# A change to a kernel

A Trainium2 kernel in Tile for eight cores. Each change is traced through the code before it is run; then its result is given, and at the end why.

## The inputs

From the reference program:

~~~python
kernel_name = 'mk_adj_ffn_d1_adj_r2_6ab273'
~~~

The reference program's inputs, by name, type and shape, before any split over the cores:

~~~text
x: bfloat16 [1354, 256]
adj: bfloat16 [1354, 1354]
L0_gnn_Wq: bfloat16 [256, 256]
L0_gnn_bq: bfloat16 [256]
L0_gnn_Wk: bfloat16 [256, 256]
L0_gnn_bk: bfloat16 [256]
L0_gnn_Wv: bfloat16 [256, 256]
L0_gnn_bv: bfloat16 [256]
L0_ffn_router_w: bfloat16 [256, 8]
L0_ffn_w1: bfloat16 [8, 256, 1024]
L0_ffn_b1: bfloat16 [8, 1024]
L0_ffn_w2: bfloat16 [8, 1024, 256]
L0_ffn_b2: bfloat16 [8, 256]
L0_ffn_gamma: bfloat16 [8, 256]
L0_ffn_beta: bfloat16 [8, 256]
~~~

## The kernel

This version passes the check below.

~~~python
import concourse.bass as bass
from concourse import mybir
from concourse.replica_groups import get_cc_xor_peer_info
AF = mybir.ActivationFunctionType
OP = mybir.AluOpType
AX = mybir.AxisListType
BF = mybir.dt.bfloat16
F32 = mybir.dt.float32
U32 = mybir.dt.uint32
ET = mybir.EngineType
N, D, F, E = 1354, 256, 1024, 8
NT = 11
TC = 170
HB = 85
C = 64
def input_shard_spec():
    return {}
def kernel(tc, ins, outs):
    nc = tc.nc
    with tc.sbuf_pool(name="sb", bufs=1) as sb, tc.psum_pool(name="ps", bufs=1) as ps:
        with tc.manual_schedule(engines={ET.PE, ET.DVE, ET.Activation, ET.Pool, ET.SP}):
            res, every = body(tc, nc, ins, sb, ps)
        gather(tc, nc, res, every, outs[0])
def gather(tc, nc, res, every, out):
    for h in range(2):
        nc.sync.dma_start(out=out[h * HB:(h + 1) * HB, :], in_=res[h][:])
    dup = 8 * TC - N
    with tc.collective(replica_groups=[list(range(8))], shared_outs=[t[:] for t in every], sems=2) as cc:
        for arm in tc.SwitchCoreId([ET.Pool], n=256):
            rank = arm.logical % 8
            if rank:
                to = get_cc_xor_peer_info(arm.logical, rank, node_id_4=arm.node_id_4)
                for h in range(2):
                    cc.remote_dma(every[h][:, rank - 1, :], res[h][:], remote_sem=cc.sems[h],
                                  pid=to.peer_pid, routing_id=to.peer_routing_id, dma_engine_mask=to.peer_dma_mask)
            else:
                inc = sum(get_cc_xor_peer_info(arm.logical + r, r, node_id_4=arm.node_id_4).peer_dma_mask.bit_count()
                          for r in range(1, 8))
                cc.wait_entry_barrier(synchronizes=[])
                for h in range(2):
                    cc.wait_inc(cc.sems[h], inc, acquire=[every[h][:]])
    rows = out[TC:7 * TC, :].rearrange("(r h p) d -> h p r d", h=2, p=HB)
    nc.sync.dma_start(out=rows[0], in_=every[0][:, :6, :])
    nc.scalar.dma_start(out=out[7 * TC:N - HB, :], in_=every[0][dup:, 6, :])
    nc.sync.dma_start(out=rows[1], in_=every[1][:, :6, :])
    nc.scalar.dma_start(out=out[N - HB:, :], in_=every[1][:, 6, :])
def body(tc, nc, ins, sb, ps):
    V, S, G, T = nc.vector, nc.scalar, nc.gpsimd, nc.tensor
    def st(shape, dt=F32, name=None, bufs=1):
        return sb.tile(shape, dt, name=name, tag=name, bufs=bufs)
    nbuf = {"A": 2, "B": 4, "C": 1, "D": 1}
    def pt(tag, dt=F32):
        w = 512 if dt == F32 else 1024
        return ps.tile([128, w], dt, name="ps_" + tag + ("f" if dt == F32 else "h"), tag=tag, bufs=nbuf[tag])
    x_sb = st([128, NT, D], BF, "x_sb")
    adj = st([HB, 2, N], BF, "adj")
    xo = st([HB + 1, 2, D], BF, "xo")
    wq = st([128, 2, D], BF, "wq")
    wk = st([128, 2, D], BF, "wk")
    wv = st([128, 2, D], BF, "wv")
    ones = st([128, 512], BF, "ones")
    V.memset(ones[:], 1.0)
    V.memset(x_sb[64:128, NT - 1, :], 0.0)
    idf = st([128, 128], F32, "idf")
    G.memset(idf[:], 0.0)
    G.affine_select(out=idf[:], in_=idf[:], compare_op=OP.not_equal, fill=1.0, base=0,
                    pattern=[[-1, 128]], channel_multiplier=1)
    def ldx(a, b, eng=nc.sync):
        eng.dma_start(out=x_sb[:, a:b, :], in_=ins["x"][a * 128:b * 128, :].rearrange("(t p) d -> p t d", p=128))
    pid = nc.sync.partition_id()
    start = nc.s_assert_within(pid * TC - (pid // 7) * (8 * TC - N), 0, N - TC,
                               skip_runtime_bounds_check_because="pid is in range(8)")
    ldx(0, 2, S)
    S.dma_start(out=wk[:], in_=ins["L0_gnn_Wk"].rearrange("(t p) d -> p t d", p=128))
    ldx(2, 5, S)
    S.preload_act_table_set("natural_log_exp_and_others")
    nc.sync.dma_start(out=xo[:HB], in_=ins["x"][bass.ds(start, TC), :].rearrange("(h p) d -> p h d", p=HB))
    nc.sync.dma_start(out=wq[:], in_=ins["L0_gnn_Wq"].rearrange("(t p) d -> p t d", p=128))
    ldx(5, 8)
    nc.sync.dma_start(out=adj[:], in_=ins["adj"][bass.ds(start, TC), :].rearrange("(h p) j -> p h j", p=HB))
    ldx(8, 10)
    nc.sync.dma_start(out=x_sb[:N - 1280, 10, :], in_=ins["x"][1280:N, :])
    rw = st([128, 2, E], BF, "rw")
    nc.sync.dma_start(out=rw[:], in_=ins["L0_ffn_router_w"].rearrange("(t p) e -> p t e", p=128))
    rows = st([64, 128], BF, "rows")
    nc.sync.dma_start(out=rows[:], in_=ins["L0_ffn_b1"].rearrange("e (t p) -> (e t) p", p=128))
    nc.sync.dma_start(out=wv[:], in_=ins["L0_gnn_Wv"].rearrange("(t p) d -> p t d", p=128))
    gam = st([E, D], BF, "gam")
    nc.sync.dma_start(out=gam[:], in_=ins["L0_ffn_gamma"][:, :])
    rows2 = st([16, 128], BF, "rows2")
    nc.sync.dma_start(out=rows2[:], in_=ins["L0_ffn_b2"].rearrange("e (t p) -> (e t) p", p=128))
    bet = st([E, D], BF, "bet")
    nc.sync.dma_start(out=bet[:], in_=ins["L0_ffn_beta"][:, :])
    w1, w2 = [], []
    for e in range(E):
        w1.append(st([128, 2, F], BF, f"w1_{e}"))
        w2.append(st([128, 8, D], BF, f"w2_{e}"))
        nc.sync.dma_start(out=w1[e][:], in_=ins["L0_ffn_w1"][e].rearrange("(t p) f -> p t f", p=128))
        nc.sync.dma_start(out=w2[e][:], in_=ins["L0_ffn_w2"][e].rearrange("(t p) d -> p t d", p=128))
    epa = st([128, 1], F32, "epa")
    V.memset(epa[:], 1e-5)
    epb = st([128, 1], F32, "epb")
    V.memset(epb[:], 1e-6)
    onf = st([128, 128], F32, "onf")
    G.memset(onf[:], 1.0)
    idb = st([128, 128], BF, "idb")
    V.tensor_copy(out=idb[:], in_=idf[:])
    id2 = st([HB, HB], BF, "id2")
    V.tensor_scalar(out=id2[:], in0=idf[:HB, :HB], scalar1=2.0, scalar2=None, op0=OP.mult)
    bqc = st([128, 2], BF, "bqc")
    G.dma_start(out=bqc[:], in_=ins["L0_gnn_bq"].rearrange("(t p) -> p t", p=128))
    bvc = st([128, 2], BF, "bvc")
    G.dma_start(out=bvc[:], in_=ins["L0_gnn_bv"].rearrange("(t p) -> p t", p=128))
    for h in range(2):
        G.dma_start(out=xo[HB:HB + 1, h, :], in_=ins["L0_gnn_bv"].rearrange("(o d) -> o d", o=1))
    iax = st([HB + 1, HB], BF, "iax")
    G.affine_select(out=iax[:], in_=idb[:HB + 1, :HB], compare_op=OP.is_ge, fill=1.0, base=HB - 1,
                    pattern=[[0, HB]], channel_multiplier=-1)
    eq = st([128, 4, 128], BF, "eq")
    G.affine_select(out=eq[:], in_=ones[:, :].rearrange("p (q r) -> p q r", q=4), compare_op=OP.is_ge, fill=0.0,
                    base=0, pattern=[[128, 4], [1, 128]], channel_multiplier=-C)
    G.affine_select(out=eq[:], in_=eq[:], compare_op=OP.is_ge, fill=0.0, base=C - 1,
                    pattern=[[-128, 4], [-1, 128]], channel_multiplier=C)
    tri = st([HB, HB], BF, "tri")
    G.affine_select(out=tri[:], in_=ones[:HB, :HB], compare_op=OP.is_ge, fill=0.0, base=0,
                    pattern=[[1, HB]], channel_multiplier=-1)
    ioe = st([HB, E], F32, "ioe")
    G.iota(ioe[:], pattern=[[1, E]], base=0, channel_multiplier=0, allow_small_or_imprecise_dtypes=True)
    iot = st([HB, C, E], BF, "iot")
    G.iota(iot[:], pattern=[[1, C], [0, E]], base=1, channel_multiplier=0, allow_small_or_imprecise_dtypes=True)
    wb = [pt("D")]
    def W(n, cols=512):
        for _ in range(n):
            T.matmul(out=wb[0][:, :cols], lhsT=ones[:, :128], rhs=ones[:, :cols], start=True, stop=True,
                     skip_group_check=True)
    def rstd(o, var, eps):
        S.activation(out=o, in_=var, func=AF.Ln, bias=eps)
        S.activation(out=o, in_=o, func=AF.Exp, scale=-0.5)
    class LN:
        def __init__(self, src, n, parts, name):
            self.src, self.n, self.parts = src, n, parts
            self.bs = st([parts, n, 6], F32, name + "_bs")
            self.mv = st([parts, n, 2], F32, name + "_mv")
            self.rs = st([parts, n], F32, name + "_rs")
            self.nm = st([parts, n], F32, name + "_nm")
        def stat(self, *idx):
            for i in idx:
                V.bn_stats(out=self.bs[:, i, :], in_=self.src[:, i, :])
        def aggr(self, *idx):
            for i in idx or range(self.n):
                V.bn_aggr(out=self.mv[:, i, :], in_=self.bs[:, i, :])
        def stats(self):
            self.stat(*range(self.n))
            self.aggr()
        def rstd(self):
            rstd(self.rs[:], self.mv[:, :, 1], 1e-5)
        def nmr(self):
            G.tensor_tensor(out=self.nm[:], in0=self.mv[:, :, 0], in1=self.rs[:], op=OP.mult)
            G.tensor_scalar(out=self.nm[:], in0=self.nm[:], scalar1=-1.0, scalar2=None, op0=OP.mult)
        def norm(self, eng, out, i):
            if eng == "A":
                S.activation(out=out, in_=self.src[:, i, :], func=AF.Identity, bias=self.nm[:, i:i + 1],
                             scale=self.rs[:, i:i + 1])
            else:
                (V if eng == "V" else G).tensor_scalar(out=out, in0=self.src[:, i, :], scalar1=self.mv[:, i, 0:1],
                                                       scalar2=self.rs[:, i:i + 1], op0=OP.subtract, op1=OP.mult)
    xnT = st([128, 2, N], BF, "xnT")
    lgs = [LN(x_sb[:, 0:4, :], 4, 128, "ln0"), LN(x_sb[:, 4:8, :], 4, 128, "ln1"), LN(x_sb[:, 8:11, :], 3, 128, "ln2")]
    lg0, lg1, lg2 = lgs
    lgo = LN(xo[:HB], 2, HB, "lno")
    xno = st([HB, 2, D], BF, "xno")
    xnoT = st([128, 2, TC], BF, "xnoT")
    dg = [st([128, 128], BF, f"dg{t}") for t in range(NT)]
    def rsj(t):
        return lgs[t // 4].rs[:, t % 4:t % 4 + 1]
    def diag(t, eng):
        if eng == "A":
            S.activation(out=dg[t][:], in_=idb[:], func=AF.Copy, scale=rsj(t))
        else:
            (V if eng == "V" else G).tensor_scalar(out=dg[t][:], in0=idb[:], scalar1=rsj(t), scalar2=None, op0=OP.mult)
    xn = st([128, NT, D], BF, "xn")
    def xnorm(eng, *ts):
        for t in ts:
            lgs[t // 4].norm(eng, xn[:, t, :], t % 4)
    def rows_of(t):
        return min(128, N - t * 128)
    def tr(a, n):
        p = pt("A")
        for i in range(n):
            m = rows_of(a + i)
            for dt in range(2):
                T.matmul(out=p[:, dt * 256 + i * 128:dt * 256 + i * 128 + m],
                         lhsT=x_sb[:m, a + i, dt * 128:(dt + 1) * 128], rhs=dg[a + i][:m, :m], start=True, stop=True)
        return p
    def ev(p, a, n, eng):
        m = min((a + n) * 128, N) - a * 128
        o = xnT[:, :, a * 128:a * 128 + m]
        i = p[:].rearrange("p (t j) -> p t j", t=2)[:, :, :m]
        V.tensor_copy(out=o, in_=i) if eng == "V" else S.copy(out=o, in_=i)
    def nmean(w, name):
        sm = st([128, 2], F32, name + "_s")
        jk = st([128, 2, D], BF, name + "_j")
        nm = st([128, 2], BF, name)
        for t in range(2):
            S.activation(out=jk[:, t, :], in_=w[:, t, :], func=AF.Copy, accum_out=sm[:, t:t + 1])
        S.mul(out=nm[:], in_=sm[:], mul=-1.0 / D)
        return nm
    W(8)
    nmk = nmean(wk, "nmk")
    s4 = st([128, 2], F32, "s4")
    j4 = st([128, 2, D], BF, "j4")
    S.activation(out=j4[:, 0, :], in_=x_sb[:, 4, :], func=AF.Copy, accum_out=s4[:, 0:1])
    S.activation(out=j4[:, 1, :], in_=x_sb[:, 4, :], func=AF.Square, accum_out=s4[:, 1:2])
    G.tensor_scalar(out=lg1.mv[:, 0, :], in0=s4[:], scalar1=1.0 / D, scalar2=None, op0=OP.mult)
    G.tensor_tensor(out=s4[:, 0:1], in0=lg1.mv[:, 0, 0:1], in1=lg1.mv[:, 0, 0:1], op=OP.mult)
    G.tensor_tensor(out=lg1.mv[:, 0, 1:2], in0=lg1.mv[:, 0, 1:2], in1=s4[:, 0:1], op=OP.subtract)
    lg0.stat(0, 1, 2)
    lgo.stats()
    lg0.stat(3)
    lg0.aggr()
    lgo.rstd()
    lg0.rstd()
    gm = st([128, 2, D], BF, "gm")
    pg = pt("C")
    for dt in range(2):
        for ot in range(2):
            l = wq[:, ot, dt * 128:(dt + 1) * 128]
            T.matmul(out=pg[:, dt * D:(dt + 1) * D], lhsT=l, rhs=wk[:, ot, :], start=(ot == 0), stop=False)
            T.matmul(out=pg[:, dt * D:(dt + 1) * D], lhsT=l, rhs=nmk[:, ot:ot + 1].to_broadcast([128, D]),
                     start=False, stop=(ot == 1))
    W(2)
    for h in range(2):
        lgo.norm("V", xno[:, h, :], h)
    S.mul(out=gm[:], in_=pg[:].rearrange("p (t d) -> p t d", t=2), mul=1.0 / 16)
    p = pt("B", BF)
    for h in range(2):
        for dt in range(2):
            T.transpose(out=p[:, dt * 256 + h * 86:dt * 256 + h * 86 + HB],
                        in_=xno[:, h, dt * 128:(dt + 1) * 128], identity=idb[:HB, :HB])
    diag(0, "V")
    diag(1, "V")
    diag(2, "A")
    diag(3, "A")
    p0 = tr(0, 2)
    for h in range(2):
        V.tensor_copy(out=xnoT[:, :, h * HB:(h + 1) * HB],
                      in_=p[:, :512].rearrange("p (t i) -> p t i", t=2)[:, :, h * 86:h * 86 + HB])
    ev(p0, 0, 2, "A")
    pk = pt("B")
    for dt in range(2):
        for ot in range(2):
            o = pk[:, dt:dt + 1]
            T.matmul(out=o, lhsT=wk[:, ot, dt * 128:(dt + 1) * 128], rhs=bqc[:, ot:ot + 1], start=(ot == 0), stop=False)
            T.matmul(out=o, lhsT=nmk[:, ot:ot + 1].to_broadcast([128, 128]), rhs=bqc[:, ot:ot + 1], start=False,
                     stop=(ot == 1))
    kb = st([128, 2], F32, "kb")
    V.tensor_scalar(out=kb[:], in0=pk[:, 0:2], scalar1=1.0 / 16, scalar2=None, op0=OP.mult)
    tT = st([128, 2, TC], BF, "tT")
    ptt = [pt("C"), pt("B")]
    for dt2 in range(2):
        for dt in range(2):
            T.matmul(out=ptt[dt2][:, :TC], lhsT=gm[:, dt, dt2 * 128:(dt2 + 1) * 128],
                     rhs=xnoT[:, dt, :], start=(dt == 0), stop=(dt == 1))
    p1 = tr(2, 2)
    for dt in range(2):
        S.activation(out=tT[:, dt, :], in_=ptt[dt][:, :TC], func=AF.Identity, bias=kb[:, dt:dt + 1])
    ev(p1, 2, 2, "A")
    pc = pt("D")
    for dt in range(2):
        T.matmul(out=pc[:, 0:E], lhsT=ones[:, :128], rhs=rw[:, dt, :], start=(dt == 0), stop=(dt == 1))
    T.matmul(out=pc[:, 8:72], lhsT=rows[:], rhs=idb[:64, :64], start=True, stop=True)
    pcs = st([128, 72], F32, "pcs")
    S.copy(out=pcs[:], in_=pc[:, :72])
    bcol = pcs[:, 8:72]
    rwc = st([128, 2, E], F32, "rwc")
    rwp = st([128, 2, 2, E], BF, "rwp")
    xnorm("G", 0, 1)
    G.tensor_scalar(out=pcs[:, 0:E], in0=pcs[:, 0:E], scalar1=-1.0 / D, scalar2=None, op0=OP.mult)
    G.tensor_tensor(out=rwc[:], in0=rw[:], in1=pcs[:, 0:E].unsqueeze(1).to_broadcast([128, 2, E]), op=OP.add)
    G.tensor_copy(out=rwp[:, :, 0, :], in_=rwc[:])
    G.tensor_tensor(out=rwp[:, :, 1, :], in0=rwc[:], in1=rwp[:, :, 0, :], op=OP.subtract)
    xnorm("G", 2, 3)
    lg1.stat(1, 2, 3)
    lg1.aggr(1, 2, 3)
    lg1.rstd()
    lg2.stats()
    diag(4, "A")
    diag(5, "A")
    diag(6, "V")
    diag(7, "V")
    xnorm("G", 4, 5, 6)
    groups = [(0, 512), (512, 1024), (1024, N)]
    sc = {}
    nr = st([HB, 3, 2], F32, "nr")
    n2 = st([HB, 2, 2], F32, "n2")
    P = st([HB, 2, NT * 128], BF, "P")
    G.memset(P[:, :, N:], 0.0)
    rsum = st([HB, 3, 2], F32, "rsum")
    def sadj(h, b, tag="B"):
        j0, j1 = groups[b]
        p = sc[h, b] = pt(tag)
        T.matmul(out=p[:HB, :j1 - j0], lhsT=id2[:], rhs=adj[:, h, j0:j1], start=True, stop=False)
    def scores(h, b):
        j0, j1 = groups[b]
        for dt in range(2):
            T.matmul(out=sc[h, b][:HB, :j1 - j0], lhsT=tT[:, dt, h * HB:(h + 1) * HB], rhs=xnT[:, dt, j0:j1],
                     start=False, stop=(dt == 1))
    def smax(h, b):
        j0, j1 = groups[b]
        V.tensor_reduce(out=(n2[:, 1, h:h + 1] if b == 2 else nr[:, b, h:h + 1]), in_=sc[h, b][:HB, :j1 - j0], axis=AX.X, op=OP.max, negate=True)
    def lmax(h):
        V.tensor_tensor(out=n2[:, 0, h:h + 1], in0=nr[:, 0, h:h + 1], in1=nr[:, 1, h:h + 1], op=OP.min)
    def expo(h, b):
        j0, j1 = groups[b]
        S.activation(out=P[:, h, j0:j1], in_=sc[h, b][:HB, :j1 - j0], func=AF.Exp, bias=n2[:, b // 2, h:h + 1],
                     accum_out=rsum[:, b, h:h + 1])
    sadj(0, 0)
    scores(0, 0)
    sadj(1, 0)
    pw = pt("C", BF)
    for dt in range(2):
        for h in range(2):
            T.transpose(out=pw[:, dt * 256 + h * 86:dt * 256 + h * 86 + HB],
                        in_=xo[:HB, h, dt * 128:(dt + 1) * 128], identity=idb[:HB, :HB])
    scores(1, 0)
    p2 = tr(4, 2)
    p3 = tr(6, 2)
    pvt = pt("D", BF)
    for dt in range(2):
        for ot in range(2):
            T.transpose(out=pvt[:, dt * D + ot * 128:dt * D + (ot + 1) * 128],
                        in_=wv[:, ot, dt * 128:(dt + 1) * 128], identity=idb[:])
    xoT = st([128, 2, 172], BF, "xoT")
    wcat = st([128, 2, D + 16], BF, "wcat")
    lg2.rstd()
    ev(p2, 4, 2, "A")
    smax(0, 0)
    ev(p3, 6, 2, "V")
    diag(8, "A")
    diag(9, "A")
    diag(10, "A")
    S.copy(out=xoT[:], in_=pw[:, :512].rearrange("p (t i) -> p t i", t=2)[:, :, :172])
    S.copy(out=wcat[:, :, :D], in_=pvt[:, :2 * D].rearrange("p (t d) -> p t d", t=2))
    smax(1, 0)
    sadj(0, 1)
    sadj(1, 1)
    scores(0, 1)
    p4 = tr(8, 2)
    scores(1, 1)
    p5 = tr(10, 1)
    ev(p4, 8, 2, "A")
    ev(p5, 10, 1, "A")
    smax(0, 1)
    lmax(0)
    smax(1, 1)
    lmax(1)
    expo(0, 0)
    expo(1, 0)
    expo(0, 1)
    expo(1, 1)
    sadj(0, 2, "D")
    sadj(1, 2, "C")
    scores(0, 2)
    scores(1, 2)
    smax(0, 2)
    smax(1, 2)
    nf = st([HB, 2], F32, "nf")
    dc = st([HB, 2, 2], F32, "dc")
    V.tensor_tensor(out=nf[:], in0=n2[:, 0, :], in1=n2[:, 1, :], op=OP.min)
    V.tensor_tensor(out=dc[:], in0=nf[:].unsqueeze(1).to_broadcast([HB, 2, 2]), in1=n2[:], op=OP.subtract)
    expo(0, 2)
    S.activation(out=dc[:], in_=dc[:], func=AF.Exp)
    expo(1, 2)
    PT = st([128, NT, TC], BF, "PT")
    tg = [range(0, 4), range(4, 8), range(8, NT)]
    pls = st([HB, 2 * E], F32, "pls")
    pxs = st([HB, 2, D], BF, "pxs")
    def ptr(b):
        p = pt("A", BF)
        for h in range(2):
            for i, t in enumerate(tg[b]):
                T.transpose(out=p[:, i * 172 + h * 86:i * 172 + h * 86 + HB], in_=P[:, h, t * 128:(t + 1) * 128],
                            identity=idb[:HB, :HB])
        return p
    def pev(b, p):
        n = len(tg[b])
        V.tensor_copy(out=PT[:, tg[b][0]:tg[b][0] + n, :].rearrange("p t (h i) -> p (t h) i", h=2),
                      in_=p[:, :n * 172].rearrange("p (t i) -> p t i", i=86)[:, :, :HB])
    def uacc(u, b, t0, t1):
        for dt in range(2):
            for t in tg[b]:
                T.matmul(out=u[dt][:, :TC], lhsT=xn[:, t, dt * 128:(dt + 1) * 128],
                         rhs=PT[:, t, :], start=(t == t0), stop=(t == t1))
    def uev(b, u):
        uT = st([128, 2, TC], BF, f"uT{b}")
        V.tensor_copy(out=uT[:, 0, :], in_=u[0][:, :TC])
        S.copy(out=uT[:, 1, :], in_=u[1][:, :TC])
        return uT
    def proj(uT, tag):
        px = [pt(tag), pt(tag)]
        for h in range(2):
            for dt in range(2):
                T.matmul(out=px[h][:HB, :D + 16], lhsT=uT[:, dt, h * HB:(h + 1) * HB], rhs=wcat[:, dt, :],
                         start=(dt == 0), stop=(dt == 1))
        return px
    q0 = ptr(0)
    pev(0, q0)
    xnorm("V", 7, 8, 9, 10)
    pv = pt("B")
    for dt in range(2):
        for ot in range(2):
            T.matmul(out=pv[:, dt * 16:(dt + 1) * 16], lhsT=wv[:, ot, dt * 128:(dt + 1) * 128],
                     rhs=rwp[:, ot].rearrange("p k e -> p (k e)"), start=(ot == 0), stop=(ot == 1))
    for h in range(2):
        for dt in range(2):
            o = pv[:HB, 256 + h * 16:256 + (h + 1) * 16]
            r = rwp[:, dt].rearrange("p k e -> p (k e)")
            T.matmul(out=o, lhsT=bvc[:, dt:dt + 1].to_broadcast([128, HB]), rhs=r, start=(dt == 0), stop=False)
            T.matmul(out=o, lhsT=xoT[:, dt, h * 86:h * 86 + HB], rhs=r, start=False, stop=(dt == 1))
    ua = [pt("B"), pt("B")]
    wb[0] = ua[1]
    W(1)
    uacc(ua, 0, 0, 7)
    q1 = ptr(1)
    pev(1, q1)
    q2 = ptr(2)
    pev(2, q2)
    acc = pt("D")
    for h in range(2):
        T.matmul(out=acc[:HB, h * D:(h + 1) * D], lhsT=iax[:], rhs=xo[:, h, :], start=(h == 0), stop=False,
                 skip_group_check=True)
    pls = st([HB, 2, 2, E], F32, "pls")
    pvl = st([128, 2, E], F32, "pvl")
    pvw = pv[:, :32].rearrange("p (t k e) -> p t k e", t=2, k=2)
    V.tensor_copy(out=pvl[:], in_=pvw[:, :, 1])
    V.tensor_copy(out=pls[:], in_=pv[:HB, 256:288].rearrange("p (h k e) -> p h k e", h=2, k=2))
    V.tensor_tensor(out=pvl[:], in0=pvw[:, :, 0], in1=pvl[:], op=OP.add)
    V.tensor_copy(out=wcat[:, :, D:D + E], in_=pvl[:])
    rsi = st([HB, 2], F32, "rsi")
    sg = st([HB, 2, 2], F32, "sg")
    G.tensor_tensor(out=rsum[:, 0, :], in0=rsum[:, 0, :], in1=rsum[:, 1, :], op=OP.add)
    G.tensor_tensor(out=sg[:], in0=rsum[:, 0:3:2, :], in1=dc[:], op=OP.mult)
    G.tensor_tensor(out=rsi[:], in0=sg[:, 0, :], in1=sg[:, 1, :], op=OP.add)
    uacc(ua, 1, 0, 7)
    V.tensor_tensor(out=wcat[:, :, D + E:], in0=pvl[:], in1=wcat[:, :, D:D + E], op=OP.subtract)
    V.reciprocal(out=rsi[:], in_=rsi[:])
    G.tensor_tensor(out=sg[:], in0=dc[:], in1=rsi[:].unsqueeze(1).to_broadcast([HB, 2, 2]), op=OP.mult)
    ub = [pt("C"), pt("B")]
    uacc(ub, 2, 8, 10)
    uTa = uev(0, ua)
    px1 = proj(uTa, "A")
    uTb = uev(1, ub)
    px2 = proj(uTb, "B")
    at = st([HB, 2, 2, D], BF, "at")
    pl = st([HB, 2, E], F32, "pl")
    for g, px in enumerate((px1, px2)):
        for h in range(2):
            S.activation(out=at[:, g, h, :], in_=px[h][:HB, :D], func=AF.Copy, scale=sg[:, g, h:h + 1])
            T.matmul(out=acc[:HB, h * D:(h + 1) * D], lhsT=idb[:HB, :HB], rhs=at[:, g, h, :], start=False,
                     stop=(g == 1 and h == 1), skip_group_check=True)
            w = pls[:, h].rearrange("p k e -> p (k e)")
            V.scalar_tensor_tensor(out=w, in0=px[h][:HB, D:D + 16], scalar=sg[:, g, h:h + 1], in1=w,
                                   op0=OP.mult, op1=OP.add)
    V.tensor_tensor(out=pl[:], in0=pls[:, :, 0], in1=pls[:, :, 1], op=OP.add)
    x1 = acc[:HB, :].rearrange("p (h d) -> p h d", h=2)
    lx = LN(x1, 2, HB, "lx")
    v8 = st([HB, 2, 8], F32, "v8")
    i8 = st([HB, 2, 8], U32, "i8")
    for h in range(2):
        V.max(out=v8[:, h, :], in_=pl[:, h, :])
    for h in range(2):
        V.max_index(out=i8[:, h, :], in_max=v8[:, h, :], in_values=pl[:, h, :])
    mk = st([HB, 2, 2, E], BF, "mk")
    V.tensor_tensor(out=mk[:], in0=ioe[:].unsqueeze(1).unsqueeze(1).to_broadcast([HB, 2, 2, E]),
                    in1=i8[:, :, 0:2].rearrange("p h k -> p k h").unsqueeze(3).to_broadcast([HB, 2, 2, E]),
                    op=OP.is_equal)
    ms = st([HB, 2, E], BF, "ms")
    V.tensor_tensor(out=ms[:], in0=mk[:, 0], in1=mk[:, 1], op=OP.add)
    lx.stats()
    lx.rstd()
    pp = pt("A")
    T.matmul(out=pp[:HB, 0:E], lhsT=tri[:], rhs=ms[:, 0, :], start=True, stop=True)
    T.matmul(out=pp[:HB, E:2 * E], lhsT=tri[:], rhs=ms[:, 1, :], start=True, stop=False)
    T.matmul(out=pp[:HB, E:2 * E], lhsT=ones[:HB, :HB], rhs=ms[:, 0, :], start=False, stop=True)
    gamb = st([128, 4, D], BF, "gamb")
    for q2 in range(2):
        p = pt("B")
        for k in range(2):
            T.matmul(out=p[:, k * D:(k + 1) * D], lhsT=eq[:E, 2 * q2 + k, :], rhs=gam[:], start=True, stop=True)
        S.copy(out=gamb[:, 2 * q2:2 * q2 + 2, :], in_=p[:].rearrange("p (t d) -> p t d", t=2))
    p2c = pt("C")
    T.matmul(out=p2c[:, :16], lhsT=rows2[:], rhs=idb[:16, :16], start=True, stop=True)
    b2c = st([128, 16], F32, "b2c")
    S.copy(out=b2c[:], in_=p2c[:, :16])
    wb[0] = pt("A")
    W(6)
    pm = st([HB, 2, E], BF, "pm")
    V.tensor_tensor(out=pm[:], in0=pp[:HB, :2 * E].rearrange("p (h e) -> p h e", h=2), in1=ms[:], op=OP.mult)
    sel = st([HB, 2, C, E], BF, "sel")
    def mksel(h):
        V.tensor_tensor(out=sel[:, h], in0=iot[:], in1=pm[:, h, :].unsqueeze(1).to_broadcast([HB, C, E]),
                        op=OP.is_equal)
    mksel(0)
    V.scalar_tensor_tensor(out=lx.nm[:], in0=lx.mv[:, :, 0], scalar=-1.0, in1=lx.rs[:], op0=OP.mult, op1=OP.mult)
    xf = st([HB, 2, D], BF, "xf")
    lx.norm("A", xf[:, 0, :], 0)
    mksel(1)
    lx.norm("A", xf[:, 1, :], 1)
    dl = st([HB, 2], F32, "dl")
    g2 = st([HB, 2, 2], F32, "g2")
    ex = st([HB, 2], F32, "ex")
    G.tensor_tensor(out=dl[:], in0=v8[:, :, 1], in1=v8[:, :, 0], op=OP.subtract)
    G.tensor_tensor(out=dl[:], in0=dl[:], in1=lx.rs[:], op=OP.mult)
    S.activation(out=ex[:], in_=dl[:], func=AF.Exp)
    G.tensor_scalar(out=dl[:], in0=ex[:], scalar1=1.0, scalar2=None, op0=OP.add)
    V.reciprocal(out=g2[:, 0, :], in_=dl[:])
    G.tensor_tensor(out=g2[:, 1, :], in0=ex[:], in1=g2[:, 0, :], op=OP.mult)
    wm = st([HB, 2, 2, E], F32, "wm")
    G.tensor_tensor(out=wm[:], in0=mk[:], in1=g2[:].unsqueeze(3).to_broadcast([HB, 2, 2, E]), op=OP.mult)
    wt = st([HB, 2, E], BF, "wt")
    G.tensor_tensor(out=wt[:], in0=wm[:, 0], in1=wm[:, 1], op=OP.add)
    xs = st([128, 2, E, C], BF, "xs")
    xsb = st([128, 2, E, C], BF, "xsb")
    for e0 in (0, 4):
        for dt in range(2):
            p = pt("B")
            for h in range(2):
                T.matmul(out=p[:, :4 * C], lhsT=xf[:, h, dt * 128:(dt + 1) * 128], rhs=sel[:, h, :, e0:e0 + 4],
                         start=(h == 0), stop=(h == 1))
            i = p[:, :4 * C].rearrange("p (c e) -> p e c", e=4)
            V.tensor_copy(out=xs[:, dt, e0:e0 + 4], in_=i) if dt == 0 else S.copy(out=xs[:, dt, e0:e0 + 4], in_=i)
    b2v = b2c[:].rearrange("p (e t) -> p t e", t=2)
    ws = st([HB, 2, E, C], BF, "ws")
    for e0 in (0, 4):
        G.tensor_tensor(out=xsb[:, :, e0:e0 + 4], in0=xs[:, :, e0:e0 + 4],
                        in1=b2v[:, :, e0:e0 + 4].unsqueeze(3).to_broadcast([128, 2, 4, C]), op=OP.add)
        if e0 == 0:
            for h in range(2):
                G.tensor_tensor(out=ws[:, h], in0=sel[:, h].rearrange("p c e -> p e c"),
                                in1=wt[:, h, :].unsqueeze(2).to_broadcast([HB, E, C]), op=OP.mult)
    every = [st([HB, 7, D], BF, f"every{h}") for h in range(2)]
    for t in every:
        G.memset(t[:], 0.0)
    hTs, pzs, zts = {}, {}, {}
    def Hst(e):
        hT = hTs[e] = st([128, 8, C], BF, "hT", bufs=3)
        pa, pb = pt("B"), pt("B")
        for ft in (3, 4, 5, 6, 7, 0, 1, 2):
            p, o = (pa, ft - 3) if ft >= 3 else (pb, ft)
            for dt in range(2):
                T.matmul(out=p[:, o * C:(o + 1) * C], lhsT=w1[e][:, dt, ft * 128:(ft + 1) * 128],
                         rhs=xs[:, dt, e, :], start=(o == 0 and dt == 0), stop=(ft in (2, 7) and dt == 1))
        for ft in range(3, 8):
            S.activation(out=hT[:, ft, :], in_=pa[:, (ft - 3) * C:(ft - 2) * C], func=AF.Relu,
                         bias=bcol[:, e * 8 + ft:e * 8 + ft + 1])
        for ft in range(3):
            V.tensor_scalar(out=hT[:, ft, :], in0=pb[:, ft * C:(ft + 1) * C], scalar1=bcol[:, e * 8 + ft:e * 8 + ft + 1],
                            scalar2=0.0, op0=OP.add, op1=OP.max)
    def Zst(e):
        q, e2 = divmod(e, 2)
        if e2 == 0:
            pzs[q] = pt("A")
        pz, hT = pzs[q], hTs[e]
        for ft in range(8):
            for dt in range(2):
                o = dt * 128 + e2 * C
                T.matmul(out=pz[:, o:o + C], lhsT=w2[e][:, ft, dt * 128:(dt + 1) * 128], rhs=hT[:, ft, :],
                         start=(e2 == 0 and ft == 0 and dt == 0), stop=(e2 == 1 and dt == 1 and ft == 7))
        if e2 == 1:
            zT = zts[q] = st([128, 2, 2, C], BF, "zT", bufs=2)
            V.tensor_tensor(out=zT[:], in0=pz[:, :256].rearrange("p (t e c) -> p t e c", t=2, e=2),
                            in1=xsb[:, :, e - 1:e + 1, :], op=OP.add)
    zgs = {}
    def Tst(q):
        z = pt("C" if q % 2 == 0 else "B")
        zT = zts[q]
        for dt in range(2):
            T.matmul(out=z[:, dt * 128:(dt + 1) * 128], lhsT=zT[:, dt].rearrange("p e c -> p (e c)"), rhs=idb[:],
                     start=True, stop=True)
        for h in range(2):
            T.matmul(out=z[:, 256 + h * HB:256 + (h + 1) * HB],
                     lhsT=ws[:, h, 2 * q:2 * q + 2, :].rearrange("p e c -> p (e c)"), rhs=idb[:HB, :HB],
                     start=True, stop=True)
        bs = st([128, 6], F32, "zbs", bufs=2)
        mv = st([128, 2], F32, "zmv", bufs=2)
        V.bn_stats(out=bs[:], in_=z[:, :D])
        V.bn_aggr(out=mv[:], in_=bs[:])
        zgs[q] = z, mv
    def Rst(q):
        z, mv = zgs[q]
        rs = st([128, 1], F32, "zrs", bufs=2)
        rstd(rs[:], mv[:, 1:2], 1e-6)
        zg = st([128, D], BF, "zg", bufs=2)
        V.scalar_tensor_tensor(out=zg[:], in0=z[:, :D], scalar=mv[:, 0:1], in1=gamb[:, q, :],
                               op0=OP.subtract, op1=OP.mult)
        wsT = st([128, TC], BF, "wsT", bufs=2)
        S.activation(out=wsT[:], in_=z[:, 256:256 + TC], func=AF.Copy, scale=rs[:])
        zgs[q] = zg, wsT
    def ACC(q):
        zg, wsT = zgs[q]
        for h in range(2):
            T.matmul(out=acc[:HB, h * D:(h + 1) * D], lhsT=wsT[:, h * HB:(h + 1) * HB], rhs=zg[:],
                     start=False, stop=(q == 3), skip_group_check=True)
    Hst(0)
    Hst(1)
    Zst(0)
    Hst(2)
    Zst(1)
    p = pt("C")
    for h in range(2):
        T.matmul(out=p[:E, h * HB:(h + 1) * HB], lhsT=wt[:, h, :], rhs=idb[:HB, :HB], start=True, stop=True)
    wtT = st([E, TC], BF, "wtT")
    S.copy(out=wtT[:], in_=p[:E, :TC])
    for h in range(2):
        T.matmul(out=acc[:HB, h * D:(h + 1) * D], lhsT=wtT[:, h * HB:(h + 1) * HB], rhs=bet[:],
                 start=False, stop=False, skip_group_check=True)
    Hst(3)
    Zst(2)
    Tst(0)
    Hst(4)
    Rst(0)
    Zst(3)
    Hst(5)
    Zst(4)
    ACC(0)
    Tst(1)
    Hst(6)
    Rst(1)
    Zst(5)
    Hst(7)
    Zst(6)
    ACC(1)
    Tst(2)
    Zst(7)
    Rst(2)
    Tst(3)
    Rst(3)
    ACC(2)
    ACC(3)
    res = [st([HB, D], BF, f"res{h}") for h in range(2)]
    V.tensor_copy(out=res[0][:], in_=acc[:HB, :D])
    S.copy(out=res[1][:], in_=acc[:HB, D:])
    return res, every
~~~

## The check

Each version is built for the chip and then run in the instruction-level simulator with its race detector on. The run must end, and the outputs must be finite and agree with the reference within bounds. A version can fail by a data race, a semaphore race, a deadlock, NaN or inf, wrong values, a read of memory that it has not written, or a refusal by the build. The simulator fills memory that was never written with NaN and refuses most reads of bytes that still belong to an earlier tile. Tile gives a tile its slot at its first write; tiles of one tag take their slots in the order in which the code first writes them, while other ready work may be reordered; a deadlock over slots is found when the kernel is built.

## Change 1, to the kernel above

~~~diff
--- before.py
+++ after.py
@@ -453,14 +453,23 @@
     px2 = proj(uTb, "B")
     at = st([HB, 2, 2, D], BF, "at")
     pl = st([HB, 2, E], F32, "pl")
-    for g, px in enumerate((px1, px2)):
-        for h in range(2):
-            S.activation(out=at[:, g, h, :], in_=px[h][:HB, :D], func=AF.Copy, scale=sg[:, g, h:h + 1])
-            T.matmul(out=acc[:HB, h * D:(h + 1) * D], lhsT=idb[:HB, :HB], rhs=at[:, g, h, :], start=False,
-                     stop=(g == 1 and h == 1), skip_group_check=True)
-            w = pls[:, h].rearrange("p k e -> p (k e)")
-            V.scalar_tensor_tensor(out=w, in0=px[h][:HB, D:D + 16], scalar=sg[:, g, h:h + 1], in1=w,
-                                   op0=OP.mult, op1=OP.add)
+    px = (px1, px2)
+    def xat(g, h):
+        S.activation(out=at[:, g, h, :], in_=px[g][h][:HB, :D], func=AF.Copy, scale=sg[:, g, h:h + 1])
+        T.matmul(out=acc[:HB, h * D:(h + 1) * D], lhsT=idb[:HB, :HB], rhs=at[:, g, h, :], start=False,
+                 stop=(g == 1 and h == 1), skip_group_check=True)
+    def xlog(g, h):
+        w = pls[:, h].rearrange("p k e -> p (k e)")
+        V.scalar_tensor_tensor(out=w, in0=px[g][h][:HB, D:D + 16], scalar=sg[:, g, h:h + 1], in1=w,
+                               op0=OP.mult, op1=OP.add)
+    xat(0, 0)
+    xlog(0, 1)
+    xat(0, 1)
+    xlog(0, 0)
+    xlog(1, 0)
+    xat(1, 0)
+    xlog(1, 1)
+    xat(1, 1)
     V.tensor_tensor(out=pl[:], in0=pls[:, :, 0], in1=pls[:, :, 1], op=OP.add)
     x1 = acc[:HB, :].rearrange("p (h d) -> p h d", h=2)
     lx = LN(x1, 2, HB, "lx")
@@ -477,11 +486,6 @@
     ms = st([HB, 2, E], BF, "ms")
     V.tensor_tensor(out=ms[:], in0=mk[:, 0], in1=mk[:, 1], op=OP.add)
     lx.stats()
-    lx.rstd()
-    pp = pt("A")
-    T.matmul(out=pp[:HB, 0:E], lhsT=tri[:], rhs=ms[:, 0, :], start=True, stop=True)
-    T.matmul(out=pp[:HB, E:2 * E], lhsT=tri[:], rhs=ms[:, 1, :], start=True, stop=False)
-    T.matmul(out=pp[:HB, E:2 * E], lhsT=ones[:HB, :HB], rhs=ms[:, 0, :], start=False, stop=True)
     gamb = st([128, 4, D], BF, "gamb")
     for q2 in range(2):
         p = pt("B")
@@ -492,6 +496,11 @@
     T.matmul(out=p2c[:, :16], lhsT=rows2[:], rhs=idb[:16, :16], start=True, stop=True)
     b2c = st([128, 16], F32, "b2c")
     S.copy(out=b2c[:], in_=p2c[:, :16])
+    pp = pt("A")
+    T.matmul(out=pp[:HB, 0:E], lhsT=tri[:], rhs=ms[:, 0, :], start=True, stop=True)
+    T.matmul(out=pp[:HB, E:2 * E], lhsT=tri[:], rhs=ms[:, 1, :], start=True, stop=False)
+    T.matmul(out=pp[:HB, E:2 * E], lhsT=ones[:HB, :HB], rhs=ms[:, 0, :], start=False, stop=True)
+    lx.rstd()
     wb[0] = pt("A")
     W(6)
     pm = st([HB, 2, E], BF, "pm")
@@ -522,13 +531,14 @@
     xs = st([128, 2, E, C], BF, "xs")
     xsb = st([128, 2, E, C], BF, "xsb")
     for e0 in (0, 4):
-        for dt in range(2):
-            p = pt("B")
-            for h in range(2):
-                T.matmul(out=p[:, :4 * C], lhsT=xf[:, h, dt * 128:(dt + 1) * 128], rhs=sel[:, h, :, e0:e0 + 4],
+        p = [pt("B"), pt("B")]
+        for h in range(2):
+            for dt in range(2):
+                T.matmul(out=p[dt][:, :4 * C], lhsT=xf[:, h, dt * 128:(dt + 1) * 128], rhs=sel[:, h, :, e0:e0 + 4],
                          start=(h == 0), stop=(h == 1))
-            i = p[:, :4 * C].rearrange("p (c e) -> p e c", e=4)
-            V.tensor_copy(out=xs[:, dt, e0:e0 + 4], in_=i) if dt == 0 else S.copy(out=xs[:, dt, e0:e0 + 4], in_=i)
+        i = [q[:, :4 * C].rearrange("p (c e) -> p e c", e=4) for q in p]
+        V.tensor_copy(out=xs[:, 0, e0:e0 + 4], in_=i[0])
+        S.copy(out=xs[:, 1, e0:e0 + 4], in_=i[1])
     b2v = b2c[:].rearrange("p (e t) -> p t e", t=2)
     ws = st([HB, 2, E, C], BF, "ws")
     for e0 in (0, 4):
@@ -571,15 +581,20 @@
             V.tensor_tensor(out=zT[:], in0=pz[:, :256].rearrange("p (t e c) -> p t e c", t=2, e=2),
                             in1=xsb[:, :, e - 1:e + 1, :], op=OP.add)
     zgs = {}
+    wps = {}
+    def Wst(q):
+        p = wps[q] = pt("C")
+        for h in range(2):
+            T.matmul(out=p[:, 256 + h * HB:256 + (h + 1) * HB],
+                     lhsT=ws[:, h, 2 * q:2 * q + 2, :].rearrange("p e c -> p (e c)"), rhs=idb[:HB, :HB],
+                     start=True, stop=True)
     def Tst(q):
-        z = pt("C" if q % 2 == 0 else "B")
+        if q < 3:
+            Wst(q)
+        z = wps[q] if q < 2 else pt("B")
         zT = zts[q]
         for dt in range(2):
             T.matmul(out=z[:, dt * 128:(dt + 1) * 128], lhsT=zT[:, dt].rearrange("p e c -> p (e c)"), rhs=idb[:],
-                     start=True, stop=True)
-        for h in range(2):
-            T.matmul(out=z[:, 256 + h * HB:256 + (h + 1) * HB],
-                     lhsT=ws[:, h, 2 * q:2 * q + 2, :].rearrange("p e c -> p (e c)"), rhs=idb[:HB, :HB],
                      start=True, stop=True)
         bs = st([128, 6], F32, "zbs", bufs=2)
         mv = st([128, 2], F32, "zmv", bufs=2)
@@ -594,45 +609,46 @@
         V.scalar_tensor_tensor(out=zg[:], in0=z[:, :D], scalar=mv[:, 0:1], in1=gamb[:, q, :],
                                op0=OP.subtract, op1=OP.mult)
         wsT = st([128, TC], BF, "wsT", bufs=2)
-        S.activation(out=wsT[:], in_=z[:, 256:256 + TC], func=AF.Copy, scale=rs[:])
+        S.activation(out=wsT[:], in_=wps[q][:, 256:256 + TC], func=AF.Copy, scale=rs[:])
         zgs[q] = zg, wsT
     def ACC(q):
         zg, wsT = zgs[q]
         for h in range(2):
             T.matmul(out=acc[:HB, h * D:(h + 1) * D], lhsT=wsT[:, h * HB:(h + 1) * HB], rhs=zg[:],
                      start=False, stop=(q == 3), skip_group_check=True)
+    wtT = st([E, TC], BF, "wtT")
     Hst(0)
     Hst(1)
     Zst(0)
     Hst(2)
+    p = pt("C")
+    for h in range(2):
+        T.matmul(out=p[:E, h * HB:(h + 1) * HB], lhsT=wt[:, h, :], rhs=idb[:HB, :HB], start=True, stop=True)
+    S.copy(out=wtT[:], in_=p[:E, :TC])
     Zst(1)
-    p = pt("C")
-    for h in range(2):
-        T.matmul(out=p[:E, h * HB:(h + 1) * HB], lhsT=wt[:, h, :], rhs=idb[:HB, :HB], start=True, stop=True)
-    wtT = st([E, TC], BF, "wtT")
-    S.copy(out=wtT[:], in_=p[:E, :TC])
-    for h in range(2):
-        T.matmul(out=acc[:HB, h * D:(h + 1) * D], lhsT=wtT[:, h * HB:(h + 1) * HB], rhs=bet[:],
-                 start=False, stop=False, skip_group_check=True)
     Hst(3)
     Zst(2)
     Tst(0)
     Hst(4)
     Rst(0)
+    for h in range(2):
+        T.matmul(out=acc[:HB, h * D:(h + 1) * D], lhsT=wtT[:, h * HB:(h + 1) * HB], rhs=bet[:],
+                 start=False, stop=False, skip_group_check=True)
     Zst(3)
     Hst(5)
     Zst(4)
-    ACC(0)
     Tst(1)
     Hst(6)
     Rst(1)
+    ACC(0)
     Zst(5)
     Hst(7)
+    Wst(3)
     Zst(6)
+    Tst(2)
+    Rst(2)
     ACC(1)
-    Tst(2)
     Zst(7)
-    Rst(2)
     Tst(3)
     Rst(3)
     ACC(2)
~~~

### Trace

1. Hunks in diff order.
 (a) The `for g, px` loop becomes `xat` and `xlog`, called in a new interleaving. It touches the `px1` tiles (tag A), the `px2` tiles (tag B), `acc` (tag D), `at` and `pls`.
 (b) `lx.rstd()` and the `pp` block (tag A) move below `gamb` and `b2c`.
 (c) The `xs` gather takes two B tiles at once, with the `h` loop outside `dt`.
 (d) `Wst(q)` is new: a C tile `wps[q]` receives the transposed `ws`. `Tst` calls it for `q < 3`, and `z` is `wps[q]` for q below 2, else a B tile.
 (e) `Rst` reads `wps[q][:, 256:256 + TC]`.
 (f) The order of the expert stages changes: the `wtT` block goes earlier, the `bet` matmuls later, `ACC(0)` later, `Wst(3)` appears after `Hst(7)`, and `Tst(2)`, `Rst(2)` come before `ACC(1)` and `Zst(7)`.

2. Hunk (a). Are all four pairs still done once? `xat` runs for (0,0), (0,1), (1,0), (1,1); `xlog` for (0,1), (0,0), (1,0), (1,1). Each `pls[:, h]` half gets g=0 and then g=1, and `pl` is formed after all four. The `acc` matmuls keep `start=False`; the bank's only `start=True` is the `iax` matmul with h=0. The `stop` flag falls on (1,1), the last call. `px` is bound to the tuple before `xat` or `xlog` runs. The vector instruction has one PSUM tensor input, `px[g][h]`, and a `[HB, 1]` pointer scalar in SBUF, which is legal.

 ScalarE and VectorE both read one `px` bank. Does something order them? The Trainium skill's PSUM page says that two engines on one bank and quadrant collide, reads included. The pairs in the new code share tiles just as closely: `xat(0,0)` sits beside `xlog(0,1)`, which uses another tile, and later `xlog(0,0)` meets the earlier `xat(0,0)`. Tile serialises same-bank accesses of two engines within a tensor, in traced order, so each pair is ordered.

3. Hunk (b). Tag A has two slots. The order of A tiles is `px1[0]`, `px1[1]`, `pp`, the warm-up tile, then `pzs`. The `pp` tile needs `px1[0]` or `px1[1]` to be released; `px1[0]` is, by `xat(0,0)` and `xlog(0,0)`, both earlier. `ms` is written before `pp`. `lx.rs` is written by `lx.rstd()` before its first readers, `lx.nm` and `lx.norm`. `lx.mv` comes from `lx.stats()`, which stays above. The B tiles for `gamb` are released by a ScalarE copy that depends on nothing below it. No bytes lose their writer here.

4. Hunk (c). `p = [pt("B"), pt("B")]` takes two of the four B slots per trip. For e0=0: h=0 starts both banks, h=1 accumulates in each. Could one `start=True` clear the other's bits? They are separate banks, since PSUM tiles are padded to one bank, so no. The copies take `i[0]` to `xs[:, 0, ...]` and `i[1]` to `xs[:, 1, ...]`, as in the old code's dt mapping. The e0=4 trip takes the other two slots. `q` inside the list comprehension is local.

5. Hunk (f), first part: the supporting rotations.
 - `hT` has three slots. `Hst(3)` needs `Zst(0)` done, `Hst(4)` needs `Zst(1)`, `Hst(7)` needs `Zst(4)`; each comes earlier on the tensor queue.
 - `zT` has two slots: `Zst(5)` writes the third tile after `Tst(0)`, and `Zst(7)` writes the fourth after `Tst(1)`.
 - `zg` and `wsT` have two slots: `Rst(2)` needs `ACC(0)`, `Rst(3)` needs `ACC(1)`, both earlier.
 - `wtT` is copied before the `bet` matmuls that read it.
 Nothing stalls in these.

6. Now tag C, with `nbuf` giving `"C": 1`. Its tiles in this region, in the order of first write:
 - `p2c`, released by `S.copy(out=b2c[:], ...)`.
 - the `p` after `Hst(2)`, released by `S.copy(out=wtT[:], ...)`.
 - `wps[0]` in `Tst(0)`, released by `Rst(0)`.
 - `wps[1]` in `Tst(1)`, released by `Rst(1)`.
 - `wps[3]`, from the bare `Wst(3)` after `Hst(7)`.
 - `wps[2]`, from `Tst(2)`, because `if q < 3: Wst(q)` holds for q=2.
 The first four hand over cleanly: each reader is issued before the next C tile is written and depends on nothing after it. The fifth and sixth are in the order 3, then 2.

7. What releases `wps[3]`? Its only reader is in `Rst(3)`: `S.activation(out=wsT[:], in_=wps[q][:, 256:256 + TC], func=AF.Copy, scale=rs[:])` with q=3. That needs `rs`, computed from `mv` of `Tst(3)`, which needs the `zT` matmuls of `Tst(3)`, themselves dependent on `Zst(7)`.

 The body is inside `tc.manual_schedule` for PE and the other engines. Read as program order per engine, the tensor queue holds `Wst(3)`, `Zst(6)`, `Wst(2)`, the z matmuls of `Tst(2)`, the matmuls of `ACC(1)`, `Zst(7)`, the matmuls of `Tst(3)`. The first matmul of `Wst(2)` waits for the single C slot, so for `Rst(3)`; `Rst(3)` waits for matmuls behind `Wst(2)` on the same queue. That is a cycle.

8. Could reordering open it? Suppose `Tst(3)` were allowed ahead of `Wst(2)`. The tag `wsT` has its tiles first written in code order, so `wsT` of `Rst(2)` comes before `wsT` of `Rst(3)`. The former reads `wps[2]`, which needs the C slot, which needs the activation that writes the latter `wsT`. So the cycle stands on slot order alone: `wps[2]` waits for the release of `wps[3]`, that release for `wsT(3)`, `wsT(3)` for `wsT(2)`, and `wsT(2)` for `wps[2]`. Nor can `wps[2]` take the slot before `wps[3]`, as C tiles too are first written in code order.

9. Hunks (d) and (e) otherwise. For q=0 and 1, z shares the bank with the `ws` transposes: columns 0–255 and 256–425, under 512. Each matmul there has `start=True` and nothing accumulates, so the cleared bits do no harm. The operands (`ws` slices `[HB, 128]`, `idb[:HB, :HB]`) are those of the removed lines. For q=2 and 3, z takes B slots freed after `Hst(7)`. `wps[3]` itself is written by `Wst(3)` before `Rst(3)` reads it, and `ws` was filled by GpSimd beforehand.

10. Weighing. No wrong value, unwritten read or operand fault turned up in hunks (a) to (e). The one fault is in tag C: a single slot, `Wst(3)` placed ahead of `Tst(2)`, and a release of the former that lies behind the latter on every schedule. A slot deadlock is found at build, before any simulated run, so it is met first. The forecast is a deadlock.

Verdict before the run: it deadlocks (chance of passing: 3 in 100).

### Result

The version deadlocked.

~~~text
concourse.bass_interp.DeadlockException: Deadlock detected!
Tile ps_Cf_1053 (needed by I-1054, InstMatmult from kernel.py::588) is waiting for a slot of tag 'C' of pool 'ps' (bufs=1); all of that tag's slots are held by ps_Cf_1033.
If the tiles on a line above must be live at the same time, raise bufs= for their tag or give some of them another tag.
Core 0, ins I-1055, InstMatmult from kernel.py::588 deadlocked waiting for instruction I-1054, InstMatmult from kernel.py::588 to start in instruction I-1055
Core 0, ins I-1057, InstMatmult from kernel.py::597 deadlocked waiting for instruction I-1055, InstMatmult from kernel.py::588 to start in instruction I-1057
Core 0, ins I-1058, InstMatmult from kernel.py::597 deadlocked waiting for instruction I-1057, InstMatmult from kernel.py::597 to start in instruction I-1058
Core 0, ins I-1061, InstBNStats from kernel.py::601 deadlocked waiting for instruction I-1058, InstMatmult from kernel.py::597 to complete in instruction I-1061
Core 0, ins I-1061, InstBNStats from kernel.py::601 deadlocked waiting for instruction I-1057, InstMatmult from kernel.py::597 to complete in instruction I-1061
Core 0, ins I-1062, InstBNStatsAggregate from kernel.py::602 deadlocked waiting for instruction I-1061, InstBNStats from kernel.py::601 to complete in instruction I-1062
Core 0, ins I-1064, InstActivation from kernel.py::137 deadlocked waiting for instruction I-1062, InstBNStatsAggregate from kernel.py::602 to complete in instruction I-1064
Core 0, ins I-1065, InstActivation from kernel.py::138 deadlocked waiting for instruction I-1064, InstActivation from kernel.py::137 to complete in instruction I-1065
Core 0, ins I-1067, InstTensorScalarPtr from kernel.py::609 deadlocked waiting for instruction I-1058, InstMatmult from kernel.py::597 to complete in instruction I-1067
Core 0, ins I-1067, InstTensorScalarPtr from kernel.py::609 deadlocked wait
~~~

## Trying a fix

Step 7 found it: ps_Cf_1033 is wps[3] from the early `Wst(3)`, and I-1054 at line 588 is the first matmul of `Wst(2)`, needing ps_Cf_1053 with bufs=1. Moving `Wst(3)` below `Rst(2)` restores the hand-over and keeps it ahead of `Zst(7)`. The message is cut.

~~~diff
--- before.py
+++ after.py
@@ -644,8 +644,8 @@
     Zst(5)
     Hst(7)
-    Wst(3)
     Zst(6)
     Tst(2)
     Rst(2)
+    Wst(3)
     ACC(1)
     Zst(7)
~~~

The C tiles now run wps[1], wps[2], wps[3], and the reader of wps[2] in `Rst(2)` waits only for `Tst(2)`, `ACC(0)` and earlier work. `Rst(3)` still finds wps[3] written, and its second `wsT` slot is freed by `ACC(1)`, which precedes it. No tile or byte is added. The remaining risk is a second fault behind the deadlock; the rotations of A, B, `hT` and `zT` show none. Chance of passing: 93 in 100.

The patched version passed the check.

The run confirms that the deadlock is gone and that nothing behind it fails the check; the patched version was not run on a chip. The patch cures the fault. It gives up the placement of `Wst(3)` before `Zst(6)`: `ACC(1)` and `Zst(7)` still follow it, and it now waits for `Rst(2)`. Hoisting `Wst(2)` instead and leaving `Wst(3)` to `Tst(3)` was another place. The other hunks passed together; no run tested them alone.

## Why change 1 failed

The rule comes from the check's statement and `"C": 1`: tiles of a tag are first written in code order, so the last reader of a one-slot tile must not depend on the next tile's first write.

In the starting kernel the transposes shared `z` inside `Tst`. There q=0 and q=2 took C, q=1 and q=3 took B, and `Rst(0)` released the C slot before `Tst(2)` needed it.

On a chip. The build stops while the instructions are being ordered, so no program exists and nothing reaches a chip.

The trace in hindsight. The forecast was right. Steps 6 and 7 decided it, and the run bears them out.

Step 9 is false in "z takes B slots freed after `Hst(7)`". Tag B has four slots; `Hst(6)` and `Hst(7)` take two each, so the two z tiles can use the pair that the readers of `Hst(6)` release, and those readers are issued before `Hst(7)`.

Step 8, on reordering, rests on the stated rule of first writes; the result shows a deadlock but not that alternative, which was not run. The trace named no second fault, and the patched version met none in the check.

To carry over. When a change splits a tile out of a stage and writes it ahead of an earlier stage's tile of the same one-slot tag, list that tag's first writes in code order and check that each tile's last reader does not depend on the next first write.
